# A change to a kernel

A Trainium2 kernel in raw Bass. Each change is traced through the code before it is run; then its result is given, and at the end why.

## The inputs

From the reference program:

~~~python
kernel_name = 'mk_seq_postln_d2_jaxref_r8_8e4852'
~~~

The reference program's inputs, by name, type and shape:

~~~text
L0_attn_x: float32 [16, 256, 128]
L0_attn_Wk: float32 [128, 128]
L0_attn_Wv: float32 [128, 128]
L0_attn_Wr: float32 [128, 128]
L0_attn_Wo: float32 [128, 128]
L0_attn_time_decay: float32 [128]
L0_attn_time_first: float32 [128]
L0_attn_mixer_scale: float32 [128]
L0_attn_Wfc: float32 [512, 128]
L0_attn_Wmlp: float32 [128, 512]
L0_attn_mlp_scale: float32 [128]
L0_ffn_Wg: float32 [128, 8]
L0_ffn_W1: float32 [8, 128, 256]
L0_ffn_b1: float32 [8, 256]
L0_ffn_W2: float32 [8, 256, 128]
L0_ffn_b2: float32 [8, 128]
L1_attn_W_qkv: float32 [128, 384]
L1_attn_b_qkv: float32 [384]
L1_attn_W_proj: float32 [128, 128]
L1_attn_b_proj: float32 [128]
L1_attn_qn_w: float32 [8]
L1_attn_kn_w: float32 [8]
L1_ffn_router_w: float32 [128, 4]
L1_ffn_router_b: float32 [4]
L1_ffn_wq: float32 [4, 128, 128]
L1_ffn_bq: float32 [4, 128]
L1_ffn_wk: float32 [4, 128, 128]
L1_ffn_bk: float32 [4, 128]
L1_ffn_wv: float32 [4, 128, 128]
L1_ffn_bv: float32 [4, 128]
L1_ffn_wo: float32 [4, 128, 128]
L1_ffn_bo: float32 [4, 128]
~~~

## The kernel

This version passes the check below. Parts that the changes do not touch are left out, as marked.

~~~python
import numpy as np
import concourse.bass as bass
from concourse import mybir
from contextlib import ExitStack
F32 = mybir.dt.float32
F16 = mybir.dt.float16
ALU = mybir.AluOpType
ACT = mybir.ActivationFunctionType
AX = mybir.AxisListType.X
B, S, D = 16, 256, 128
P = 128
T = S // P
CB = 2
CT, CS = CB * T, CB * S
CHUNKS = B // CB
FC = 4 * D // P
E0, HB = 8, 2
E1 = 4
H, HD = 16, 8
G, J = 4, 4
SLOT = P // J
U = 1 + E1
HALVES = G * T * 2
LEAD = 6
X_T, KV, R = 1, 2, 3
MIX, X1_OUT, X1_T = 5, 5, 7
FC_0, MLP, MLP_OUT = 8, 12, 13
Q_T, Q_OUT, K_T, K_OUT = 2, 4, 3, 3
OUT_T, NORMALISE, Y_T = 6, 7, 10
LOGITS = 10
PROJECT, PROJECT_OUT = 11, 11
X4_T, SHIFT_T = 11, 11
QKV, QKV_OUT = 13, 13
LOW_SUMS, HIGH_SUMS = 13, 3
HIGH = 0
RMS_EPS, LN_EPS = 1e-6, 1e-5
MASKED = -60000.0
DMA = 16
SHIFT_ROW, MASK_ROW = 3 * HD, 3 * HD + 1
class Unit:
    def __init__(self, sig, u, n, parity):
        self.s, self.u, self.n, self.parity = sig, u, n, parity
class LayerZeroSignals:
    def __init__(self, sem):
        self.ssq_ready = sem("ssq_ready")
        self.rstd_ready = sem("rstd_ready")
        self.xn_ready = sem("xn_ready")
        self.xT_ps = sem("xT_ps")
        self.xT_ready = sem("xT_ready")
        self.k_ps = sem("k_ps")
        self.k_sb_ready = sem("k_sb_ready")
        self.v_ps = sem("v_ps")
        self.r_ps = sem("r_ps")
        self.er_ready = sem("er_ready")
        self.kv_ready = sem("kv_ready")
        self.mixT_ready = sem("mixT_ready")
        self.mix_ps = sem("mix_ps")
        self.x1_ready = sem("x1_ready")
        self.fc_ps = sem("fc_ps")
        self.zhalf_ready = sem("zhalf_ready")
        self.h_ready = sem("h_ready")
        self.hfc_ready = sem("hfc_ready")
        self.mlp_ps = sem("mlp_ps")
        self.lnvar_ready = sem("lnvar_ready")
        self.logit_ps = sem("logit_ps")
        self.lg_ready = sem("lg_ready")
        self.pexp_ready = sem("pexp_ready")
        self.score_ready = sem("score_ready")
        self.scoreT_ps = sem("scoreT_ps")
        self.scoreT_ready = sem("scoreT_ready")
        self.acc0_ps = sem("acc0_ps")
        self.acc0_used = sem("acc0_used")
        self.acc_ready = sem("acc_ready")
        self.hmoe_ps = sem("hmoe_ps")
        self.hmoe_ready = sem("hmoe_ready")
        self.ymoe_ps = sem("ymoe_ps")
        self.ymoe_used = sem("ymoe_used")
        self.dve_step = sem("dve_step")
        self.pool_step = sem("pool_step")
        self.act_step = sem("act_step")
        self.numbers = range(self.ssq_ready.num, self.act_step.num + 1)
class GroupSignals:
    def __init__(self, sem):
        self.qkv_ps = sem("qkv_ps")
        self.qkv_ready = sem("qkv_ready")
        self.qkms_ready = sem("qkms_ready")
        self.rqk_ready = sem("rqk_ready")
# ... lines 88 to 111 left out
        self.yT_ps = sem("yT_ps")
        self.yT_ready = sem("yT_ready")
        self.proj_ps = sem("proj_ps")
        self.proj_used = sem("proj_used")
# ... lines 116 to 127 left out
        self.acc0_used = sem("acc0_used")
        self.x4_ready = sem("x4_ready")
        self.x4T_ps = sem("x4T_ps")
        self.x4T_ready = sem("x4T_ready")
        self.x4_used = sem("x4_used")
        self.y_ready = sem("y_ready")
        self.dve_step = sem("dve_step")
        self.pool_step = sem("pool_step")
        self.numbers = range(self.qkv_ps.num, self.pool_step.num + 1)
def program(nc, a, out):
    with ExitStack() as ctx:
        def sb(name, shape, dt=F32):
            return ctx.enter_context(nc.sbuf_tensor(name, shape, dt))
        def sem(name):
            return ctx.enter_context(nc.semaphore(name))
# ... lines 143 to 161 left out
        mlp_scale = sb("mlp_scale", [P, D])
        ident = sb("ident", [P, P])
        ident16 = sb("ident16", [P, P], F16)
        half = sb("half", [P, 2 * T * H])
        prio = sb("prio", [P, E0])
        ew = sb("ew", [D, 2])
        ew_bc = sb("ew_bc", [D, S])
        x4_all = sb("x4_all", [P, B * T, D])
        ps = ctx.enter_context(nc.psum_tensor("ps", [P, 8, 512], F32))
        loaded = sem("loaded")
# ... lines 172 to 182 left out
        l0 = LayerZeroSignals(lambda name: sem(f"{name}_l0"))
        sets = [GroupSignals(lambda name, p=p: sem(f"{name}_g{p}")) for p in range(2)]
        loads = [
            (wkvr[:], a["wkvr"].rearrange("c i o -> i c o")), (wo0[:], a["wo0"]), (decay[:], a["decay"]),
# ... lines 187 to 196 left out
        CONSTS = 3
        def meet(eng):
            eng.drain().then_inc(batch_done, 1)
            eng.wait_ge(cleared, 1)
            eng.sem_inc(passed, 1)
        def meet_and_clear(pool):
            pool.drain().then_inc(batch_done, 1)
            pool.wait_ge(batch_done, 4)
            pool.sem_clear(l0.numbers)
            pool.sem_clear(batch_done)
            pool.sem_inc(cleared, 1)
            pool.wait_ge(passed, 3)
            pool.sem_clear(passed)
            pool.sem_clear(cleared)
        def tiles(x, t=T):
            return x.rearrange("p (t d) -> p t d", t=t)
        def softmax_top2(v, link, sig, src, n_e, n_t, bias, lg, pr, tk, oh1, oh2, st, exp_count):
            def bc(x):
                return x.unsqueeze(2).broadcast_to([P, n_t, n_e])
            pb = prio[:, 0:n_e].unsqueeze(1).broadcast_to([P, n_t, n_e])
            def before_exp():
                if bias is not None:
                    link(v.tensor_tensor(lg, src, bias[:].unsqueeze(1).broadcast_to([P, n_t, n_e]), ALU.add))
                else:
                    link(v.tensor_copy(lg, src))
                link(v.reduce_max(st[:, 0, :], lg, AX))
                v.tensor_tensor(lg, lg, bc(st[:, 0, :]), ALU.subtract).then_inc(sig.lg_ready, 1)
            def first_largest(src, top, one_hot):
                link(v.reduce_max(top, src, AX))
                link(v.tensor_tensor(tk, src, bc(top), ALU.is_equal))
                link(v.tensor_tensor(tk, tk, pb, ALU.mult))
                link(v.reduce_max(st[:, 5, :], tk, AX))
                link(v.tensor_tensor(one_hot, bc(st[:, 5, :]), pb, ALU.is_equal))
            def after_exp():
                v.wait_ge(sig.pexp_ready, exp_count)
                link(v.reduce_sum(st[:, 1, :], pr, AX))
                link(v.reciprocal(st[:, 2, :], st[:, 1, :]))
                link(v.tensor_tensor(pr, pr, bc(st[:, 2, :]), ALU.mult))
                first_largest(pr, st[:, 3, :], oh1)
                link(v.scalar_tensor_tensor(lg, oh1, -2.0, pr, ALU.mult, ALU.add))
            def second():
                first_largest(lg, st[:, 4, :], oh2)
                link(v.tensor_tensor(oh1, oh1, oh2, ALU.add))
            return before_exp, after_exp, second
        with nc.Block() as block:
            @block.sync
            def _(sp):
                for dst, src in loads:
                    sp.dma_start(dst, src, allow_slow_non_contiguous=True).then_inc(loaded, DMA)
            @block.gpsimd
            def _(pool):
                pool.memset(ident[:], 0.0).then_inc(const_ready, 1)
                pool.memset(half[:], -0.5)
                for e in range(E0):
                    last = pool.memset(prio[:, e:e + 1], float(E0 - e))
                last.then_inc(const_ready, 1)
                pool.wait_ge(const_ready, 1)
                pool.affine_select(out=ident[:], in_=ident[:], compare_op=ALU.not_equal, fill=1.0, base=0,
                                   pattern=[[-1, P]], channel_multiplier=1).then_inc(const_ready, 1)
                pool.wait_ge(const_ready, CONSTS)
            @block.scalar
            def _(act):
                act.wait_ge(loaded, DMA * len(loads))
                act.activation(ew[:, 0:1], decay[:, 0:1], ACT.Exp).then_inc(exp_decay, 1)
                act.wait_ge(exp_decay, 1)
                act.activation(decay[:, 0:1], ew[:, 0:1], ACT.Exp, scale=-1.0).then_inc(exp_decay, 1)
                act.activation(ew[:, 1:2], decay[:, 1:2], ACT.Exp).then_inc(exp_decay, 1)
            @block.vector
            def _(v):
                v.wait_ge(const_ready, CONSTS)
                v.tensor_copy(ident16[:], ident[:]).then_inc(ew_ready, 1)
                v.wait_ge(exp_decay, 3)
                v.tensor_scalar(ew_bc[:], decay[:, 0:1].broadcast_to([D, S]), 1.0, None,
                                ALU.mult).then_inc(ew_ready, 1)
            @block.tensor
            def _(pe):
                pe.wait_ge(loaded, DMA * len(loads))
                pe.wait_ge(ew_ready, 2)
        with ExitStack() as ph:
            def sb1(name, shape, dt=F32):
                return ph.enter_context(nc.sbuf_tensor(name, shape, dt))
# ... lines 278 to 314 left out
            def chunk(x, c, t=None):
                return x[:, bass.ds(c * CT, CT), :] if t is None else x[:, bass.ds(c * CT + t, 1), :].rearrange("p a d -> p (a d)")
            def over_chunks(eng, experts, ahead, sync):
                for i in range(2 * E0):
                    ahead(i, 0)
                sync(eng)
                with eng.Fori(0, CHUNKS - 1) as c:
                    for i in range(2 * E0):
                        experts(i, c)
                        ahead(i, c + 1)
                    experts(2 * E0, c)
                    sync(eng)
                for i in range(2 * E0 + 1):
                    experts(i, CHUNKS - 1)
            @block.sync
            def _(sp):
                for c in range(2):
                    lo, hi = (0, CT) if c == 0 else (CT, B * T)
                    sp.dma_start(x_all[:, lo:hi, :], a["x"].rearrange("b (t p) d -> p (b t) d", p=P)[:, lo:hi, :])\
                      .then_inc(x_loaded, DMA)
# ... lines 335 to 337 left out
                def inverse_root(k, src, scale, eps):
                    steps[0] += 1
                    pool.tensor_scalar(var[:, k, :], src, scale, eps, ALU.mult, ALU.add).then_inc(s.pool_step, 1)
                    pool.wait_ge(s.pool_step, steps[0])
                    pool.tensor_tensor(rstd[:, k, :], var[:, k, :], half[:, 0:CT], ALU.pow).then_inc(s.rstd_ready, 1)
                def ahead(i, c):
                    if i == 0:
                        pool.wait_ge(s.ssq_ready, 1)
                        inverse_root(0, ssq[:, 0, :], 1.0 / D, RMS_EPS)
                    if i == X1_OUT + 1:
                        pool.wait_ge(s.ssq_ready, 2)
                        inverse_root(1, ssq[:, 1, :], 1.0 / D, RMS_EPS)
                    if i == MLP_OUT:
                        pool.wait_ge(s.lnvar_ready, 1)
                        inverse_root(2, mv[:, 0, :, 1], 1.0, LN_EPS)
                def experts(i, c):
                    if i == 2 * E0:
                        pool.wait_ge(s.acc_ready, 1)
                        inverse_root(3, mv[:, 1, :, 1], 1.0, LN_EPS)
                def sync(eng):
                    meet_and_clear(eng)
                    steps[0] = 0
# ... lines 360 to 362 left out
            def _(act):
                act.wait_ge(x_loaded, 2 * DMA)
                def ahead(i, c):
# ... lines 366 to 370 left out
                    if i == X_T:
                        act.wait_ge(s.xT_ps, 1)
                        act.copy(xT[:], ma).then_inc(s.xT_ready, 1)
                    if i == KV:
                        act.wait_ge(s.k_ps, 1)
                        act.copy(k_sb[:], ma).then_inc(s.k_sb_ready, 1)
                    if i == R:
                        act.wait_ge(s.r_ps, 1)
# ... lines 379 to 384 left out
                    if i == X1_T:
                        act.wait_ge(s.xT_ps, 2)
                        act.copy(xT[:], ma).then_inc(s.xT_ready, 1)
                    if FC_0 <= i < FC_0 + FC:
                        f = i - FC_0
                        act.wait_ge(s.fc_ps, f + 1)
                        act.activation(z_half[:, f, :], (mb, ma)[f % 2], ACT.Copy, scale=0.5).then_inc(s.zhalf_ready, 1)
                    if i == 15:
                        act.wait_ge(s.xT_ps, 3)
                        act.copy(x3T[:], mb).then_inc(s.xT_ready, 1)
                def experts(i, c):
                    if i == 1:
# ... lines 397 to 405 left out
                    if i == 5:
                        act.wait_ge(s.scoreT_ps, 1)
                        act.copy(scoreT[:], mb[0:E0, :]).then_inc(s.scoreT_ready, 1)
                over_chunks(act, experts, ahead, meet)
            @block.vector
            def _(v):
                v.wait_ge(x_loaded, 2 * DMA)
                steps = [0]
                def link(ins):
                    steps[0] += 1
                    ins.then_inc(s.dve_step, 1)
                    v.wait_ge(s.dve_step, steps[0])
                def bn(k, src):
                    for t in range(CT):
                        last = v.bn_stats(bn6[:, k, t, :], src[:, t, :])
                    link(last)
                    for t in range(CT):
                        last = v.bn_aggr(mv[:, k, t, :], bn6[:, k, t, :])
                    return last
                def apply(k, src, dst):
                    for t in range(CT):
                        last = v.tensor_scalar(dst(t), src[:, t, :], mv[:, k, t, 0:1], rstd[:, 2 + k, t:t + 1],
                                               ALU.subtract, ALU.mult)
                    return last
# ... lines 430 to 479 left out
                def experts(i, c):
# ... lines 481 to 493 left out
                    if i >= 3 and i % 2 == 1 or i == 2 * E0:
                        for e in ([0] if i == 3 else [(i - 3) // 2] if i < 2 * E0 else [E0 - 1]):
                            v.wait_ge(s.ymoe_ps, e + 1)
                            for t in range(CT):
                                last = v.scalar_tensor_tensor(acc[:, t, :], y_bank[e % 2][:, t * D:(t + 1) * D],
                                                              score[:, t, e:e + 1], (x3[:, 1] if e == 0 else acc)[:, t, :],
                                                              ALU.mult, ALU.add)
                            last.then_inc(s.ymoe_used, 1)
# ... lines 502 to 506 left out
                    if i == 2 * E0:
                        bn(1, acc).then_inc(s.acc_ready, 1)
                        v.wait_ge(s.rstd_ready, 4 if ahead_too[0] else 1)
                        link(apply(1, acc, lambda t: chunk(x4_all, c, t)))
                def sync(eng):
                    meet(eng)
                    steps[0] = 0
                ahead_too = [True]
                def last_too(i, c):
                    ahead_too[0] = not isinstance(c, int)
                    experts(i, c)
                over_chunks(v, last_too, ahead, sync)
            @block.tensor
            def _(pe):
                def mm(o, l, r, start=True, stop=True):
                    return pe.matmul(o, l, r, start=start, stop=stop)
                def transposes(dst, src):
                    for t in range(CT):
                        last = pe.transpose(dst[:, t * P:(t + 1) * P], src[:, t, :], ident[:])
                    return last
                def ahead(i, c):
# ... lines 528 to 564 left out
                def experts(i, c):
# ... lines 566 to 573 left out
                    if i == 4:
# ... lines 575 to 577 left out
                        for t in range(CT):
                            last = pe.transpose(mb[0:E0, t * P:(t + 1) * P], score[:, t, :], ident[:])
                        last.then_inc(s.scoreT_ps, 1)
                    if i == 6:
# ... lines 582 to 595 left out
                def hidden(e):
                    if e >= 2:
                        pe.wait_ge(s.hmoe_ready, e - 1)
                    for k in range(HB):
                        last = mm(h_bank[e % 2][:, k, :], w1[:, e, k * P:(k + 1) * P], x3T[:])
                    last.then_inc(s.hmoe_ps, 1)
                over_chunks(pe, experts, ahead, meet)
        def unit(group, u):
            return Unit(sets[group % 2], u, u if group < B - 1 else u - 1, group % 2)
        def norms_of(unit):
            return 1 if unit.u == 0 or unit.n < unit.u else 2
        def units(group):
            return [unit(group, u) if (u == 0 and group < B - 1) or (u > 0 and group >= 0) else None for u in range(U)]
        def over_units(eng, period):
            def group(g, n, chain):
                seq = [units(g - 1)[-1]] + units(g) + (units(g + 1) if g + 1 < B else [None] * U)
                for p in range(U):
                    period(p, g, n, chain, seq[p:p + 5])
# ... lines 614 to 624 left out
        with ExitStack() as ph:
            def sb2(name, shape, dt=F32):
                return ph.enter_context(nc.sbuf_tensor(name, shape, dt))
            x4 = sb2("x4", [P, T, D])
            x4T = sb2("x4T", [D, S])
            x5 = sb2("x5", [P, T, D])
            x5T = sb2("x5T", [D, S])
# ... lines 632 to 661 left out
            PB = 4
# ... lines 663 to 667 left out
            def s_bank(i):
                return ps[:, i % 2, :]
            def max_bank(i):
                return ps[:, 2 + i % 2, :]
            def o_bank(i):
                return ps[:, 4 + i, :]
            m0, m1 = ps[:, 6, :], ps[:, 7, :]
            both = ps[:, 6:8, :]
            rden_t = rden[:].rearrange("p (b t h) -> p b t h", b=2, t=T)
            with nc.Block() as block:
                @block.gpsimd
                def _(pool):
                    for x in (q_split, k_split, zero_row):
                        pool.memset(x[:].bitcast(F32), 0.0).then_inc(const_ready, 1)
                    pool.memset(v_ext[:], 0.0).then_inc(const_ready, 1)
                    pool.wait_ge(const_ready, CONSTS + 4)
                    pool.memset(q_split[:, :, :, MASK_ROW:MASK_ROW + 1], 1.0)
                    for h in range(0, H, J):
                        pool.memset(k_split[:, :, h:h + 1, SHIFT_ROW:SHIFT_ROW + 1], 1.0)
                    for u in range(U):
                        last = pool.memset(v_ext[:, u, :, :, HD:HD + 1], 1.0)
                    last.then_inc(const_ready, 1)
                    pool.wait_ge(const_ready, CONSTS + 5)
                @block.vector
                def _(v):
                    v.memset(q_diag[:].bitcast(F32), 0.0).then_inc(diag_clear, 1)
                    v.wait_ge(diag_clear, 1)
            block = ph.enter_context(nc.Block())
            def hand_back(eng, p, g):
                if p == 1 and g >= -1:
                    eng.drain().then_inc(done[(g - 1) % 2], 1)
            def await_clean(eng, p, g):
                if p == 2 and g >= -1:
                    eng.wait_ge(clean[(g + 1) % 2], 1)
                    eng.drain()
            def half_of(i, nxt, nxt2):
                return (nxt, i + LEAD) if i + LEAD < HALVES else (nxt2, i + LEAD - HALVES)
            @block.sync
            def _(sp):
                def period(p, g, n, chain, k):
                    prev, cur, nxt, nxt2, nxt3 = k
                    hand_back(sp, p, g)
                    if prev:
                        sp.wait_ge(prev.s.probs_ready, (prev.n + 1) * HALVES)
                        sp.dma_start(q_diag[SHIFT_ROW:SHIFT_ROW + 1, prev.u], zero_row[:]).then_inc(prev.s.row_cleared, DMA)
                    if nxt2:
                        sp.wait_ge(nxt2.s.qT_ready, nxt2.n + 1)
                        for j in range(J):
                            sp.dma_start(q_diag[SLOT * j:SLOT * (j + 1), nxt2.u, j, :, :], qT[SLOT * j:SLOT * (j + 1), :, :])\
                              .then_inc((nxt2.s.diag01_ready, nxt2.s.diag23_ready)[j // 2], DMA)
                    if nxt:
                        sp.wait_ge(nxt.s.mT_ready, nxt.n + 1)
                        sp.dma_start(q_diag[SHIFT_ROW:SHIFT_ROW + 1, nxt.u], mT[:, nxt.u, :]).then_inc(nxt.s.shift_ready, DMA)
                    if prev:
                        sp.wait_ge(prev.s.row_cleared, (prev.n + 1) * DMA)
                    await_clean(sp, p, g)
                    if prev and p == 0:
                        sp.wait_ge(prev.s.y_ready, 1)
                        sp.dma_start(out[bass.ds(n - 1, 1), :, :].rearrange("b (t p) d -> p (b t) d", p=P),
                                     y[:, prev.parity]).then_inc(stored, DMA)
                over_units(sp, period)
                sp.wait_ge(stored, DMA * B)
            @block.gpsimd
            def _(pool):
                steps = {0: 0, 1: 0}
                def link(ins, chain):
                    steps[chain] += 1
                    ins.then_inc(sets[chain].pool_step, 1)
                    pool.wait_ge(sets[chain].pool_step, steps[chain])
                def part(x, c):
                    return x[:].rearrange("p t h s -> p (t h) s")[:, :, c * HD:(c + 1) * HD]
                def low_parts(unit):
                    pool.wait_ge(unit.s.high_ready, 2 * unit.n + 1)
                    pool.tensor_tensor(part(q_split, 2), qkv[:, 0].rearrange("p t (h d) -> p (t h) d", h=H),
                                       part(q_split, 0), ALU.subtract).then_inc(unit.s.q_split_ready, 1)
                    if unit.u == 0:
                        pool.memset(k_split[:, :, :, MASK_ROW:MASK_ROW + 1], 0.0)
                    else:
                        for t in range(T):
                            pool.tensor_copy(k_split[:, t, :, MASK_ROW:MASK_ROW + 1],
                                             key_mask[:, unit.parity, t, unit.u - 1:unit.u].unsqueeze(1).broadcast_to([P, H, 1]))
                    pool.wait_ge(unit.s.high_ready, 2 * unit.n + 2)
                    pool.tensor_tensor(part(k_split, 1), qkv[:, 1].rearrange("p t (h d) -> p (t h) d", h=H),
                                       part(k_split, 0), ALU.subtract).then_inc(unit.s.k_split_ready, 1)
                def inverse_root(unit, k):
                    link(pool.tensor_scalar(var[:, k, :], mv[:, k, :, 1], 1.0, LN_EPS, ALU.mult, ALU.add), unit.parity)
                    pool.tensor_tensor(rstd[:, k, :], var[:, k, :], half[:, 0:T], ALU.pow).then_inc(unit.s.rstd_ready, 1)
                def period(p, g, n, chain, k):
                    prev, cur, nxt, nxt2, nxt3 = k
                    hand_back(pool, p, g)
                    if p == 2 and g >= -1:
                        q = (g - 1) % 2
                        pool.wait_ge(done[q], 5)
                        pool.sem_clear(sets[q].numbers)
                        pool.sem_clear(done[q])
                        pool.sem_clear(clean[1 - q])
                        pool.sem_inc(clean[q], 1)
                        steps[q] = 0
                        await_clean(pool, p, g)
                    if p == 2 and nxt3:
                        if g >= -1:
                            pool.wait_ge(sets[g % 2].x4_used, 1)
                        pool.tensor_copy(x4[:], x4_all[:, bass.ds((n + 2) * T, T), :]).then_inc(nxt3.s.x4_ready, 1)
                    if nxt2 and nxt2.u == 0:
                        low_parts(nxt2)
                    if prev and prev.u in (0, U - 1):
                        pool.wait_ge(prev.s.lnvar_ready, norms_of(prev))
                        inverse_root(prev, 0 if prev.u == 0 else 1)
                    if nxt3:
                        pool.wait_ge(nxt3.s.qkv_ready, nxt3.n + 1)
                        pool.tensor_copy(v_ext[:, nxt3.u, :, :, 0:HD],
                                         qkv[:, 2].rearrange("p t (h d) -> p t h d", h=H)).then_inc(nxt3.s.v_ready, 1)
                        if nxt3.u == 0:
                            pool.wait_ge(nxt3.s.qkms_ready, 1)
                            link(pool.tensor_scalar(ms[:], ms[:], 1.0 / HD, RMS_EPS, ALU.mult, ALU.add), nxt3.parity)
                            pool.tensor_tensor(rqk[:], ms[:], half[:], ALU.pow).then_inc(nxt3.s.rqk_ready, 1)
                        else:
                            if nxt3.u == 1:
                                pool.wait_ge(sets[1 - nxt3.parity].route_ready, 1)
                            low_parts(nxt3)
                over_units(pool, period)
            @block.scalar
            def _(act):
                def high_parts(unit, src, dst, places):
                    x = qkv[:, src].rearrange("p t (h d) -> p (t h) d", h=H)
                    for place in places:
                        last = act.copy(dst[:].rearrange("p t h s -> p (t h) s")[:, :, place * HD:(place + 1) * HD], x)
                    last.then_inc(unit.s.high_ready, 1)
                def period(p, g, n, chain, k):
                    prev, cur, nxt, nxt2, nxt3 = k
                    hand_back(act, p, g)
                    for i in range(HALVES):
                        if cur:
                            act.wait_ge(cur.s.s_ps, cur.n * HALVES + i + 1)
                            act.activation(probs[:, (i // 2) % PB, 2 * (i % 2):2 * (i % 2) + 2, :].rearrange("p j s -> p (j s)"),
                                           s_bank(i), ACT.Exp, scale=HD ** -0.5 if cur.u == 0 else 0.5)\
                               .then_inc(cur.s.probs_ready, 1)
                        if i == 1 and p == 2 and -1 <= g < B - 1:
                            act.wait_ge(sets[g % 2].x5T_ps, 1)
                            act.copy(x5T[:], m0[:, 0:S]).then_inc(sets[g % 2].x5T_ready, 1)
                        if i == 1 and p == 3 and g >= -1 and g < B - 1:
                            act.wait_ge(sets[g % 2].scoreT_ps, 1)
                            act.copy(scoreT[:], m0[0:E1, 0:S]).then_inc(sets[g % 2].scoreT_ready, 1)
                        if i == HIGH and nxt2:
                            if nxt2.u == 0:
                                act.wait_ge(nxt2.s.qn_ready, 1)
                            else:
                                act.wait_ge(nxt2.s.qkv_ready, nxt2.n + 1)
                            high_parts(nxt2, 0, q_split, (0, 1))
                        if i == HIGH + 1 and nxt2:
                            high_parts(nxt2, 1, k_split, (0, 2))
                        if i == HIGH_SUMS and prev:
                            act.wait_ge(prev.s.pv_done, prev.n * (HALVES // 2) + HALVES // 2)
                            act.copy(oT[:, 2:4, :].rearrange("p g s -> p (g s)"), o_bank(1)).then_inc(prev.s.oT_ready, 1)
                        if i == Y_T and prev:
                            act.wait_ge(prev.s.yT_ps, prev.n + 1)
                            act.copy(yT[:], m0[:, 0:S]).then_inc(prev.s.yT_ready, 1)
                        if i == Q_OUT and nxt2:
                            act.wait_ge(nxt2.s.tq_ps, nxt2.n + 1)
                            act.copy(qT[:, 0:2].rearrange("p g s -> p (g s)"), m1.bitcast(F16)[:, 0:2 * S])
                        if i == Q_OUT + 1 and nxt2:
                            act.copy(qT[:, 2:4].rearrange("p g s -> p (g s)"), m1.bitcast(F16)[:, 2 * S:4 * S])\
                               .then_inc(nxt2.s.qT_ready, 1)
                        if i == LOGITS + 2 and p == 2 and g >= -1 and g < B - 1:
                            act.wait_ge(sets[g % 2].lg_ready, 1)
                            act.activation(pr[:], lg[:], ACT.Exp).then_inc(sets[g % 2].pexp_ready, 1)
                        if i == LOW_SUMS and cur:
                            act.wait_ge(cur.s.pv_done, cur.n * (HALVES // 2) + HALVES // 4)
                            act.copy(oT[:, 0:2, :].rearrange("p g s -> p (g s)"), o_bank(0)).then_inc(cur.s.oT_ready, 1)
                        if i == X4_T + 1 and p == 2:
                            await_clean(act, p, g)
                            if nxt3:
                                act.wait_ge(nxt3.s.x4T_ps, 1)
                                act.copy(x4T[:], m0[:, 0:S]).then_inc(nxt3.s.x4T_ready, 1)
                        if i == SHIFT_T + 1 and nxt:
                            act.wait_ge(nxt.s.mT_ps, nxt.n + 1)
                            act.copy(mT[:, nxt.u], m0.bitcast(F16)[0:H, 0:S]).then_inc(nxt.s.mT_ready, 1)
                over_units(act, period)
            @block.vector
            def _(v):
                steps = {0: 0, 1: 0}
                now = [0]
                def link(ins):
                    chain = now[0]
                    steps[chain] += 1
                    ins.then_inc(sets[chain].dve_step, 1)
                    v.wait_ge(sets[chain].dve_step, steps[chain])
                def layer_norm(unit, k, src, dst, dst_sem):
                    for t in range(T):
                        last = v.bn_stats(bn6[:, t, :], src[:, t, :])
                    link(last)
                    for t in range(T):
                        last = v.bn_aggr(mv[:, k, t, :], bn6[:, t, :])
                    last.then_inc(unit.s.lnvar_ready, 1)
                    yield
                    v.wait_ge(unit.s.rstd_ready, norms_of(unit))
                    for t in range(T):
                        last = v.tensor_scalar(dst[:, t, :], src[:, t, :], mv[:, k, t, 0:1], rstd[:, k, t:t + 1],
                                               ALU.subtract, ALU.mult)
                    last.then_inc(dst_sem, 1)
                    yield
                def period(p, g, n, chain, k):
                    prev, cur, nxt, nxt2, nxt3 = k
                    if p == 0:
                        steps[chain] = 0
                    now[0] = chain
                    hand_back(v, p, g)
                    own = sets[g % 2]
                    routing = p in (2, 3) and -1 <= g < B - 1
                    if routing:
                        parts = softmax_top2(v, link, own, m1.rearrange("p (t x) -> p t x", t=T)[:, :, 0:E1], E1, T,
                                             router_b, lg[:], pr[:], tk[:], oh1[:], oh2[:], st, 1)
                    if nxt2 and nxt2.u == 0:
                        v.wait_ge(nxt2.s.rqk_ready, 1)
                        qk = qkv[:, 0:2].rearrange("p c t (h d) -> p (c t h) d", h=H)
                        link(v.tensor_tensor(qk, qk, rqk[:].unsqueeze(2).broadcast_to([P, 2 * T * H, HD]), ALU.mult))
                        for c in range(2):
                            qc = qkv[:, c].rearrange("p t (h d) -> p (t h) d", h=H)
                            last = v.tensor_tensor(qc, qc, qk_w[:, c, :].unsqueeze(1).broadcast_to([P, T * H, HD]), ALU.mult)
                        last.then_inc(nxt2.s.qn_ready, 1)
                    for i in range(HALVES):
# ... lines 889 to 912 left out
                        if i == LOGITS and routing and p == 2:
                            v.wait_ge(own.logit_ps, 1)
                            parts[0]()
                        if i == LOGITS + 1 and p == 3 and routing:
                            v.wait_ge(own.acc0_ps, 1)
                            v.tensor_tensor(acc[:, 1 - g % 2], tiles(m1[:, 0:T * D]), x5[:], ALU.add).then_inc(own.acc0_used, 1)
                        if i == K_OUT and nxt2:
                            v.wait_ge(nxt2.s.tk_ps, nxt2.n + 1)
                            v.tensor_copy(kT[:, nxt2.u, 0:2].rearrange("p g s -> p (g s)"), m0.bitcast(F16)[:, 0:2 * S])
                        if i == K_OUT + 1 and nxt2:
                            v.tensor_copy(kT[:, nxt2.u, 2:4].rearrange("p g s -> p (g s)"), m0.bitcast(F16)[:, 2 * S:4 * S])\
                             .then_inc(nxt2.s.kT_ready, 1)
                        if i == LOGITS + 3 and routing and p == 2:
                            parts[1]()
                        if i == LOGITS + 4 and routing and p == 2:
                            parts[2]()
                            link(v.tensor_scalar(key_mask[:, 1 - g % 2], oh1[:], -MASKED, MASKED, ALU.mult, ALU.add))
                            v.tensor_tensor(w_tok[:, 1 - g % 2], oh1[:], pr[:], ALU.mult).then_inc(own.route_ready, 1)
                        if i == PROJECT_OUT and prev:
                            v.wait_ge(prev.s.proj_ps, prev.n + 1)
                            pj = tiles(m1[:, 0:T * D])
                            if prev.u == 0:
                                v.tensor_tensor(x5_sum[:], pj, bproj[:].unsqueeze(1).broadcast_to([P, T, D]),
                                                ALU.add).then_inc(prev.s.proj_used, 1)
                                v.wait_ge(prev.s.proj_used, prev.n + 1)
                                v.tensor_tensor(x5_sum[:], x5_sum[:], x4[:], ALU.add).then_inc(prev.s.x4_used, 1)
                                v.wait_ge(prev.s.x4_used, 1)
                                norm = layer_norm(prev, 0, x5_sum, x5, prev.s.x5_ready)
                            else:
                                a_ = acc[:, prev.parity]
                                v.tensor_tensor(a_, a_, pj, ALU.add).then_inc(prev.s.proj_used, 1)
# ... lines 944 to 957 left out
                        if i == QKV_OUT + 1 and nxt3:
                            last.then_inc(nxt3.s.qkv_ready, 1)
                            if nxt3.u == 0:
                                v.wait_ge(nxt3.s.qkv_ready, 1)
                                link(v.tensor_tensor(sq[:], qkv[:, 0:2], qkv[:, 0:2], ALU.mult))
                                v.reduce_sum(ms[:], sq[:].rearrange("p c t (h d) -> p (c t h) d", h=H), AX)\
# ... lines 964 to 966 left out
            def _(pe):
                def mm(o, l, r, start=True, stop=True):
                    return pe.matmul(o, l, r, start=start, stop=stop)
                def scores(unit, i, before):
                    g, t, jp = i // 4, i // 2 % T, i % 2
                    if i == 0:
                        pe.wait_ge(unit.s.shift_ready, (unit.n + 1) * DMA)
                    if i >= 2:
                        pe.wait_ge(unit.s.probs_ready, unit.n * HALVES + i - 1)
                    elif before:
                        pe.wait_ge(before.s.probs_ready, before.n * HALVES + HALVES - 1 + i)
                    mm(s_bank(i), kT[:, unit.u, g, t * P:(t + 1) * P], q_diag[:, unit.u, 2 * jp:2 * jp + 2, g, :])\
                        .then_inc(unit.s.s_ps, 1)
                def weigh(unit, i):
                    g, t = i // T, i % T
                    pe.wait_ge(unit.s.probs_ready, unit.n * HALVES + 2 * i + 2)
                    if i == 0:
                        pe.wait_ge(unit.s.v_ready, unit.n + 1)
                    for j in range(J):
                        last = mm(o_bank(g // 2)[SLOT * j:SLOT * (j + 1), (g % 2) * S:(g % 2 + 1) * S],
                                  v_ext[:, unit.u, t, J * g + j, :], probs[:, i % PB, j, :], start=t == 0, stop=t == T - 1)
                    last.then_inc(unit.s.pv_done, 1)
                def max_scores(unit, m, before):
                    t, g, jp = m // (2 * G), m // 2 % G, m % 2
                    if m == 0:
                        pe.wait_ge(unit.s.diag01_ready, (unit.n + 1) * (2 * DMA))
                        pe.wait_ge(unit.s.kT_ready, unit.n + 1)
                    if m == 1:
                        pe.wait_ge(unit.s.diag23_ready, (unit.n + 1) * (2 * DMA))
                    if m >= 2:
                        pe.wait_ge(unit.s.smax_used, unit.n * HALVES + m - 1)
                    elif before:
                        pe.wait_ge(before.s.smax_used, before.n * HALVES + HALVES - 1 + m)
                    for j in range(2):
                        last = mm(max_bank(m)[:, j * S:(j + 1) * S], q_diag[:, unit.u, 2 * jp + j, g, t * P:(t + 1) * P],
                                  kT[:, unit.u, g, :])
                    last.then_inc(unit.s.smax_ps, 1)
                def turn(unit, dst, src, written, ready):
                    pe.wait_ge(written, unit.n + 1)
                    for g in range(G):
                        for t in range(T):
                            last = pe.transpose(dst.bitcast(F16)[:, g * S + t * P:g * S + (t + 1) * P],
                                                src[:, t, J * g:J * (g + 1), :].rearrange("p h s -> p (h s)"), ident16[:])
                    last.then_inc(ready, 1)
                def period(p, g, n, chain, k):
                    prev, cur, nxt, nxt2, nxt3 = k
                    own = sets[g % 2]
                    hand_back(pe, p, g)
                    routing = -1 <= g < B - 1
                    for i in range(HALVES):
                        if i + 1 < HALVES and cur:
                            scores(cur, i + 1, prev)
                        unit, m = half_of(i, nxt, nxt2)
                        if unit:
                            max_scores(unit, m, nxt if unit is nxt2 else None)
                        if i == 1 and prev:
                            weigh(prev, HALVES // 2 - 1)
                        if i >= 3 and i % 2 == 1 and cur:
                            if i in (3, 11) and prev:
                                pe.wait_ge(prev.s.oT_ready, 2 * prev.n + (1 if i == 3 else 2))
                            weigh(cur, (i - 3) // 2)
                        if i == 1 and p in (2, 3) and routing:
                            if nxt2:
                                pe.wait_ge(nxt2.s.qkv_ready, nxt2.n + 1)
                            if p == 2:
                                pe.wait_ge(own.x5_ready, 1)
                                for t in range(T):
                                    last = pe.transpose(m0[:, t * P:(t + 1) * P], x5[:, t, :], ident[:])
                                last.then_inc(own.x5T_ps, 1)
                            else:
                                pe.wait_ge(own.route_ready, 1)
                                for t in range(T):
                                    last = pe.transpose(m0[0:E1, t * P:(t + 1) * P], w_tok[:, 1 - g % 2, t, :], ident[:])
                                last.then_inc(own.scoreT_ps, 1)
                        if i == Q_T and nxt2:
                            turn(nxt2, m1, q_split, nxt2.s.q_split_ready, nxt2.s.tq_ps)
                        if i == K_T:
                            if p == 2 and routing:
                                pe.wait_ge(own.x5T_ready, 1)
                            if p == 3 and routing:
                                pe.wait_ge(own.scoreT_ready, 1)
                            if nxt2:
                                turn(nxt2, m0, k_split, nxt2.s.k_split_ready, nxt2.s.tk_ps)
                        if i == OUT_T and nxt2:
                            pe.wait_ge(nxt2.s.kT_ready, nxt2.n + 1)
                        if i == OUT_T + 1 and nxt2:
                            pe.wait_ge(nxt2.s.qT_ready, nxt2.n + 1)
                        if i in (OUT_T, OUT_T + 1) and prev:
                            b = i - OUT_T
                            pe.wait_ge(prev.s.oT_ready, 2 * prev.n + b + 1)
                            for t in range(T):
                                for g_ in range(2):
                                    last = pe.transpose(both[:, b, (2 * t + g_) * P:(2 * t + g_ + 1) * P],
                                                        oT[:, 2 * b + g_, t * P:(t + 1) * P], ident[:])
                            last.then_inc(prev.s.oN_ps, 1)
                        if i == Y_T and prev:
                            pe.wait_ge(prev.s.yn_ready, prev.n + 1)
                            for t in range(T):
                                last = pe.transpose(m0[:, t * P:(t + 1) * P], y_n[:, t, :], ident[:])
                            last.then_inc(prev.s.yT_ps, 1)
                        if i == LOGITS and routing and prev:
                            pe.wait_ge(prev.s.yn_ready, prev.n + 1)
                        if i == LOGITS and routing and p == 2:
                            for t in range(T):
                                last = mm(m1[:, t * S:t * S + E1], x5T[:, t * P:(t + 1) * P], router_w[:])
                            last.then_inc(own.logit_ps, 1)
                        if i == LOGITS and routing and p == 3:
                            for t in range(T):
                                last = mm(m1[:, t * D:(t + 1) * D], scoreT[:, t * P:(t + 1) * P], bo[:])
                            last.then_inc(own.acc0_ps, 1)
                        if i == PROJECT:
                            if p == 2 and routing:
                                pe.wait_ge(own.lg_ready, 1)
                            if p == 3 and routing:
                                pe.wait_ge(own.acc0_used, 1)
                            if prev:
                                pe.wait_ge(prev.s.yT_ready, prev.n + 1)
                                for t in range(T):
                                    last = mm(m1[:, t * D:(t + 1) * D], yT[:, t * P:(t + 1) * P], wproj[:, prev.u, :])
                                last.then_inc(prev.s.proj_ps, 1)
                        if i == min(X4_T, SHIFT_T) and prev:
                            pe.wait_ge(prev.s.yT_ready, prev.n + 1)
                        if i == X4_T and p == 2:
                            await_clean(pe, p, g)
                            if nxt3:
                                pe.wait_ge(nxt3.s.x4_ready, 1)
                                for t in range(T):
                                    last = pe.transpose(m0[:, t * P:(t + 1) * P], x4[:, t, :], ident[:])
                                last.then_inc(nxt3.s.x4T_ps, 1)
                        if i == SHIFT_T:
                            if p == 2 and nxt3:
                                pe.wait_ge(nxt3.s.x4T_ready, 1)
                            if nxt:
                                pe.wait_ge(nxt.s.mneg_ready, nxt.n + 1)
                                for t in range(T):
                                    last = pe.transpose(m0.bitcast(F16)[0:H, t * P:(t + 1) * P], mneg[:, nxt.u, t, :], ident16[:])
                                last.then_inc(nxt.s.mT_ps, 1)
                        if i == QKV and prev:
                            pe.wait_ge(prev.s.proj_used, prev.n + 1)
                        if i == QKV + 1 and nxt:
                            pe.wait_ge(nxt.s.mT_ready, nxt.n + 1)
                        if i in (QKV, QKV + 1) and nxt3:
                            t = QKV + 1 - i
                            src = x4T if nxt3.u == 0 else x5T
                            mm(both[:, t, 0:3 * D], src[:, t * P:(t + 1) * P], wqkv[:, nxt3.u, :]).then_inc(nxt3.s.qkv_ps, 1)
                        if i == HALVES - 1 and nxt:
                            scores(nxt, 0, cur)
                over_units(pe, period)
def kernel(**inputs):
    import concourse.bacc as bacc
    from concourse.bass_utils import run_bass_kernel_spmd
    f = {k: np.ascontiguousarray(v) for k, v in inputs.items()}
    c = np.ascontiguousarray
    a = {
        "x": f["L0_attn_x"],
        "wkvr": c(np.stack([f["L0_attn_Wk"].T, f["L0_attn_Wv"].T, f["L0_attn_Wr"].T])),
        "wo0": c(f["L0_attn_Wo"].T),
        "decay": c(np.stack([f["L0_attn_time_decay"], f["L0_attn_time_first"]], axis=1)),
        "mixer_scale": f["L0_attn_mixer_scale"],
        "wfc": c(f["L0_attn_Wfc"].T),
        "wmlp": c(f["L0_attn_Wmlp"].T),
        "mlp_scale": f["L0_attn_mlp_scale"],
        "wg": f["L0_ffn_Wg"], "w1": f["L0_ffn_W1"], "b1": f["L0_ffn_b1"], "w2": f["L0_ffn_W2"], "b2": f["L0_ffn_b2"],
        "wqkv": c(np.concatenate([f["L1_attn_W_qkv"][None],
                                  np.concatenate([f["L1_ffn_wq"], f["L1_ffn_wk"], f["L1_ffn_wv"]], axis=2)])),
        "bqkv": c(np.concatenate([f["L1_attn_b_qkv"][None],
                                  np.concatenate([f["L1_ffn_bq"], f["L1_ffn_bk"], f["L1_ffn_bv"]], axis=1)])),
        "wproj": c(np.concatenate([f["L1_attn_W_proj"][None], f["L1_ffn_wo"]])),
        "bproj": f["L1_attn_b_proj"],
        "bo": f["L1_ffn_bo"],
        "qk_w": c(np.stack([f["L1_attn_qn_w"], f["L1_attn_kn_w"]])),
        "router_w": f["L1_ffn_router_w"], "router_b": f["L1_ffn_router_b"],
    }
    nc = bacc.Bacc("TRN2", target_bir_lowering=False, num_devices=1)
    aps = {k: nc.dram_tensor("in_" + k, v.shape, F32, kind="ExternalInput").ap() for k, v in a.items()}
    out = nc.dram_tensor("out_0", (B, S, D), F32, kind="ExternalOutput").ap()
    program(nc, aps, out)
    r = run_bass_kernel_spmd(nc, [{"in_" + k: v for k, v in a.items()}], core_ids=[0])
    return r.results[0]["out_0"]
~~~

## The check

Each version is built for the chip and then run in the instruction-level simulator with its race detector on. The run must end, and the outputs must be finite and agree with the reference within bounds. A version can fail by a data race, a semaphore race, a deadlock, NaN or inf, wrong values, a read of memory that it has not written, or a refusal by the build. The simulator fills memory that was never written with NaN and refuses most reads of bytes that still belong to an earlier tile. The race detector takes semaphore waits and drains, with what follows from them, as order. Queue order serves between TensorE's matmuls and transposes, except in the row-tile case below; on another engine it does not order a compute instruction's write after an earlier compute instruction's read, whatever the distance. It also counts as data races, when nothing orders them, two engines on one PSUM bank and 32-partition quadrant, reads included; two matmuls from different row tiles of one tiling mode into one bank and quadrant; and two Pool instructions in which different Q7 cores both read or both write the same 16 partitions, the cores being counted from each operand's start partition. A wait on an engine's compute instruction covers its earlier compute instructions. Most reads of SBUF or PSUM bytes last written under another tensor's name are refused, padding included.

## Change 1, to the kernel above

~~~diff
--- before.py
+++ after.py
@@ -29,7 +29,7 @@
 OUT_T, NORMALISE, Y_T = 6, 7, 10
 LOGITS = 10
 PROJECT, PROJECT_OUT = 11, 11
-X4_T, SHIFT_T = 11, 11
+SHIFT_T = 11
 QKV, QKV_OUT = 13, 13
 LOW_SUMS, HIGH_SUMS = 13, 3
 HIGH = 0
@@ -764,15 +764,15 @@
                         pool.sem_inc(clean[q], 1)
                         steps[q] = 0
                         await_clean(pool, p, g)
-                    if p == 2 and nxt3:
-                        if g >= -1:
-                            pool.wait_ge(sets[g % 2].x4_used, 1)
-                        pool.tensor_copy(x4[:], x4_all[:, bass.ds((n + 2) * T, T), :]).then_inc(nxt3.s.x4_ready, 1)
                     if nxt2 and nxt2.u == 0:
                         low_parts(nxt2)
                     if prev and prev.u in (0, U - 1):
                         pool.wait_ge(prev.s.lnvar_ready, norms_of(prev))
                         inverse_root(prev, 0 if prev.u == 0 else 1)
+                    if p == (1 if g >= -1 else 2) and g + 1 < B - 1:
+                        if g >= -1:
+                            pool.wait_ge(sets[g % 2].x4_used, 1)
+                        pool.tensor_copy(x4[:], x4_all[:, bass.ds((n + 2) * T, T), :]).then_inc(sets[g % 2].x4_ready, 1)
                     if nxt3:
                         pool.wait_ge(nxt3.s.qkv_ready, nxt3.n + 1)
                         pool.tensor_copy(v_ext[:, nxt3.u, :, :, 0:HD],
@@ -805,6 +805,9 @@
                         if i == 1 and p == 2 and -1 <= g < B - 1:
                             act.wait_ge(sets[g % 2].x5T_ps, 1)
                             act.copy(x5T[:], m0[:, 0:S]).then_inc(sets[g % 2].x5T_ready, 1)
+                        if i == 1 and p == 2 and nxt3:
+                            act.wait_ge(sets[g % 2].x4T_ps, 1)
+                            act.copy(x4T[:], m0[:, S:2 * S]).then_inc(sets[g % 2].x4T_ready, 1)
                         if i == 1 and p == 3 and g >= -1 and g < B - 1:
                             act.wait_ge(sets[g % 2].scoreT_ps, 1)
                             act.copy(scoreT[:], m0[0:E1, 0:S]).then_inc(sets[g % 2].scoreT_ready, 1)
@@ -834,11 +837,8 @@
                         if i == LOW_SUMS and cur:
                             act.wait_ge(cur.s.pv_done, cur.n * (HALVES // 2) + HALVES // 4)
                             act.copy(oT[:, 0:2, :].rearrange("p g s -> p (g s)"), o_bank(0)).then_inc(cur.s.oT_ready, 1)
-                        if i == X4_T + 1 and p == 2:
+                        if i == SHIFT_T:
                             await_clean(act, p, g)
-                            if nxt3:
-                                act.wait_ge(nxt3.s.x4T_ps, 1)
-                                act.copy(x4T[:], m0[:, 0:S]).then_inc(nxt3.s.x4T_ready, 1)
                         if i == SHIFT_T + 1 and nxt:
                             act.wait_ge(nxt.s.mT_ps, nxt.n + 1)
                             act.copy(mT[:, nxt.u], m0.bitcast(F16)[0:H, 0:S]).then_inc(nxt.s.mT_ready, 1)
@@ -1025,6 +1025,13 @@
                             if i in (3, 11) and prev:
                                 pe.wait_ge(prev.s.oT_ready, 2 * prev.n + (1 if i == 3 else 2))
                             weigh(cur, (i - 3) // 2)
+                        if i == 1 and p == 2 and nxt3:
+                            if nxt2:
+                                pe.wait_ge(nxt2.s.qkv_ready, nxt2.n + 1)
+                            pe.wait_ge(own.x4_ready, 1)
+                            for t in range(T):
+                                last = pe.transpose(m0[:, S + t * P:S + (t + 1) * P], x4[:, t, :], ident[:])
+                            last.then_inc(own.x4T_ps, 1)
                         if i == 1 and p in (2, 3) and routing:
                             if nxt2:
                                 pe.wait_ge(nxt2.s.qkv_ready, nxt2.n + 1)
@@ -1041,6 +1048,8 @@
                         if i == Q_T and nxt2:
                             turn(nxt2, m1, q_split, nxt2.s.q_split_ready, nxt2.s.tq_ps)
                         if i == K_T:
+                            if p == 2 and nxt3:
+                                pe.wait_ge(own.x4T_ready, 1)
                             if p == 2 and routing:
                                 pe.wait_ge(own.x5T_ready, 1)
                             if p == 3 and routing:
@@ -1084,18 +1093,10 @@
                                 for t in range(T):
                                     last = mm(m1[:, t * D:(t + 1) * D], yT[:, t * P:(t + 1) * P], wproj[:, prev.u, :])
                                 last.then_inc(prev.s.proj_ps, 1)
-                        if i == min(X4_T, SHIFT_T) and prev:
-                            pe.wait_ge(prev.s.yT_ready, prev.n + 1)
-                        if i == X4_T and p == 2:
+                        if i == SHIFT_T:
                             await_clean(pe, p, g)
-                            if nxt3:
-                                pe.wait_ge(nxt3.s.x4_ready, 1)
-                                for t in range(T):
-                                    last = pe.transpose(m0[:, t * P:(t + 1) * P], x4[:, t, :], ident[:])
-                                last.then_inc(nxt3.s.x4T_ps, 1)
-                        if i == SHIFT_T:
-                            if p == 2 and nxt3:
-                                pe.wait_ge(nxt3.s.x4T_ready, 1)
+                            if prev:
+                                pe.wait_ge(prev.s.yT_ready, prev.n + 1)
                             if nxt:
                                 pe.wait_ge(nxt.s.mneg_ready, nxt.n + 1)
                                 for t in range(T):
~~~

### Trace

1. The hunks in order:
 - `X4_T` is removed and `SHIFT_T = 11` stays.
 - Pool: the `x4` copy moves from p == 2 to p == 1 (p == 2 for g = -2), placed after `inverse_root`. It signals `sets[g % 2].x4_ready`.
 - Act, i == 1, p == 2: `x4T` is copied from `m0[:, S:2 * S]`.
 - Act: `await_clean` moves from i = 12 to i = 11, and the old `x4T` copy goes.
 - PE, i == 1, p == 2: the `x4` transposes go into `m0[:, S:2S]` before the x5 ones.
 - PE, `K_T`: a wait on `own.x4T_ready` is added.
 - PE, i == 11: the old transposes and the `x4T_ready` wait go; `await_clean` and the `yT_ready` wait stay.

2. Which unit is which? `seq[p:p + 5]` at p = 2 gives prev u1, cur u2, nxt u3, nxt2 u4 of group g, and nxt3 = u0 of group g+1. At p = 1, prev is u0 of group g and nxt3 is u4. The new guard `g + 1 < B - 1` equals the existence of nxt3 at p = 2: g = 13 gives 14 < 15, g = 14 gives none. So copy, transposes and wait come in the same groups. `over_units` is partly left out; the printed guards imply a g = -2 prologue reaching p = 2. The batch index `(n + 2) * T` is the same expression within one group's `n`.

3. Signal sets: does `sets[g % 2]` get cleared between uses? Pool clears `sets[(g - 1) % 2]` at p == 2 of g, after `done` reaches 5. For g = -2 the set is 0: pool increments `x4_ready`, PE waits for it at p = 2, and set 0 is cleared at g = -1, p = 2, after every engine's hand_back at p = 1. Group 0 then counts from 0 at its p = 1. For g = 0 to 13, set g % 2 was cleared at p = 2 of g-1, and PE and Act passed `await_clean` there. Each wait for 1 meets one increment. Using the old set (g+1) % 2 at p = 1 would have come before its clear; `own` avoids that.

4. Is `x4` overwritten too early? At p = 1 DVE does `x5_sum + x4` with `.then_inc(prev.s.x4_used, 1)` and prev.u == 0 in set g % 2; pool waits for `sets[g % 2].x4_used`. The earlier PE transposes, from p = 2 of g-1, precede PE's `proj_ps` of p = 1, which DVE waits for before `x4_used`. Both readers are therefore covered, and pool's own earlier write is too, through `x4_ready` and PE. DVE's next read, at g+1, comes after `x4_ready`, PE and `proj_ps`. At g = -2 there is no earlier reader.

5. Does pool reach the copy? At p = 1 it first waits for `lnvar_ready` of u0, which DVE signals after `x4_used`; the `x4_used` wait is then already met. The copy comes before pool's `nxt3` block. That matters: Act's second `high_parts` for u4 is at p = 2, i == 1, after Act's new `x4T_ps` wait, and pool's `low_parts(u4)` of p = 1 waits for `high_ready` 2n+2. Chain: pool copy, PE transposes, Act copy, `high_parts`, pool `low_parts`. It goes one way. A copy left in pool's p == 2 would have closed a cycle; here it does not.

6. Does PE at i = 1 wait for something Act gives only later? Act's i = 1 first waits for `s_ps` count 2, issued by PE at i = 0. PE's `scores(cur, 2)` needs the first probs, from Act's i = 0. The x4 block needs u4's `qkv_ready`, from DVE's p = 1, i = 14, and `x4_ready`. Then come `x5_ready` and the x5 transposes. Act waits in the order `x5T_ps`, then `x4T_ps`, while PE issues x4 first and x5 second. PE needs nothing from Act between the two, so no cycle forms.

7. PSUM bank 6 before the transposes: the last users in the previous period are the qkv matmul at i = 14, read by DVE, and the mT and yT copies by Act. The line `pe.wait_ge(nxt2.s.qkv_ready, nxt2.n + 1)` covers the DVE read; PE had already waited for `mT_ready` at QKV + 1 and for `yT_ready`. At g = -1 nxt2 is None and p = 1 has no qkv matmul; the last reader of m0 is the yT copy, covered by `yT_ready`. At g = -2 the phase has only begun.

8. Bank 6 while Act reads: the Trainium skill's PSUM page counts access by two engines to the same bank and quadrant at once as a collision, disjoint columns included. Could Act read columns 256 to 511 while PE writes columns 0 to 255? With routing (g >= -1) Act first waits for `x5T_ps`, which follows every transpose of i = 1. At g = -2 no x5 transposes exist. Afterwards PE's i = 2 `turn` goes to m1, and `weigh` uses banks 4 and 5. The next PE write to m0 is at K_T = 3, after both `x4T_ready` and `x5T_ready`. At g = -2, where no `turn` happens, the wait still stands before the QKV writes. The collision question closes.

9. Shapes: `m0[:, S + t * P:S + (t + 1) * P]` ends at column 512 for t = 1, within one 2 KiB bank. These are fp32 transposes into fp32 PSUM, and Act reads [128, 256] into `x4T`, which is [D, S]. The transposes' clearing of bits touches no open group, since nothing accumulates in m0 there.

10. `x4T`: its previous readers are the qkv matmuls at p = 2 of g-1. Act writes after `x4T_ps`, an increment behind them on PE; the TensorE page says matmuls complete in program order. The new reads at i = 13 and 14 follow PE's `x4T_ready` wait at K_T.

11. Removed waits: SHIFT_T's mneg transposes into m0 once needed `x4T_ready`. The last m0 reader there is now the yT copy, and `yT_ready` is still waited for at i = 11. `await_clean` on PE still precedes `nxt3.s.qkv_ps` at i = 13. Act at i = 11 waits for `clean`, which pool gives at its p = 2 start once `low_parts(u4)` is done; Act fed that at i = 0 and 1. Act touches no signal of the nxt3 set later in p = 2, so the place of its wait is harmless.

12. A remaining use of `X4_T` inside left-out DVE lines would break the build; those lines are not printed, and no printed line keeps the name.

13. The riskiest new access is the `x4` transposes sharing bank 6 with the x5 ones. It is closed by Act taking `x5T_ps` first and by PE's two waits at K_T. The next riskiest is pool's early overwrite of `x4`, closed by `x4_used`. No fault is found; the forecast is a pass.

Verdict before the run: it passes the check (chance of passing: 90 in 100).

### Result

The version passed the check.

## Why change 1 passed

A near version deadlocked:

~~~text
DeadlockException: Deadlock detected!
simulate(): machine quiescent with 33 timeline(s) still parked — deadlock:
  core 0 I-1231: parked on SemWait { wait: SyncWait { sync_type: semaphore, id: 162, ant_name: Some("qT_ready_g0"), wait_mode: sem_ge_imm, wait_value: Some(5), wait_reg: None }, receive_overhead_ns: 0 }
  core 0 I-1614: parked on SemWait { wait: SyncWait { sync_type: semaphore, id: 156, ant_name: Some("high_ready_g0"), wait_mode: sem_ge_imm, wait_value: Some(10), wait_reg: None }, receive_overhead_ns: 35 }
[cut]
~~~

From that version to this one:

~~~diff
--- before.py
+++ after.py
@@ -756,8 +756,4 @@
                     prev, cur, nxt, nxt2, nxt3 = k
                     hand_back(pool, p, g)
-                    if p == 2 and nxt3:
-                        if g >= -1:
-                            pool.wait_ge(sets[g % 2].x4_used, 1)
-                        pool.tensor_copy(x4[:], x4_all[:, bass.ds((n + 2) * T, T), :]).then_inc(sets[g % 2].x4_ready, 1)
                     if p == 2 and g >= -1:
                         q = (g - 1) % 2
@@ -774,4 +770,8 @@
                         pool.wait_ge(prev.s.lnvar_ready, norms_of(prev))
                         inverse_root(prev, 0 if prev.u == 0 else 1)
+                    if p == (1 if g >= -1 else 2) and g + 1 < B - 1:
+                        if g >= -1:
+                            pool.wait_ge(sets[g % 2].x4_used, 1)
+                        pool.tensor_copy(x4[:], x4_all[:, bass.ds((n + 2) * T, T), :]).then_inc(sets[g % 2].x4_ready, 1)
                     if nxt3:
                         pool.wait_ge(nxt3.s.qkv_ready, nxt3.n + 1)
~~~

The riskiest point is where Pool refills `x4`, because PE now waits for `own.x4_ready` at p == 2, i == 1, and Act waits there for `x4T_ps` before it runs `high_parts(nxt2, 1, k_split, (0, 2))` at `HIGH + 1`. Pool's `low_parts(nxt3)` for u4, in the period p == 1, waits for exactly that `high_ready`.

In the near version the copy stood at the top of Pool's p == 2, behind this wait. The message shows `high_ready_g0` parked for 10. The only printed waits on that signal are in `low_parts`, and 2 * 4 + 2 = 10 is unit 4's second one. The cycle is Pool on Act, Act on PE (first `x5T_ps`, whose transposes PE issues only after the `x4` ones, then `x4T_ps`), PE on Pool's copy. The printed lines do not carry the engines of the parked instructions, and the list is cut, so the last two links come from the code. The wait for `qT_ready_g0` at 5 is unit 4's too, likely downstream, since Act copies `qT` only at i = 4 and 5.

In the passing version `if p == (1 if g >= -1 else 2) and g + 1 < B - 1:` puts the copy before the `nxt3` block, so `x4_ready` depends on nothing Act does in p == 2. The deciding rule is from the code: Pool cannot reach an increment placed behind its own unmet wait.

On a chip. No chip run of this version is shown, and a pass in the simulator leaves that open.

The trace in hindsight. The forecast was right. Step 5 decided it: it named the chain "pool copy, PE transposes, Act copy, `high_parts`, pool `low_parts`" and said that a copy left in p == 2 closes a cycle, which the near version's message bears out with 10 = 2 * 4 + 2. Step 12 was left on unprinted DVE lines; the build's success settles that no live use of `X4_T` remained. Step 2 inferred the g = -2 start from printed guards, with `over_units` partly left out. The pass also settles, for the simulator, the bank 6 sharing of step 8 and the set choice of step 3.

To carry over. When a change makes an engine wait earlier for a value from another engine, follow the producer's queue back and check that no wait placed before the producing instruction needs work that the waiting engines do only afterwards.
